# A change to a kernel

A Trainium2 kernel in raw Bass. Each change is traced through the code before it is run; then its result is given, and at the end why.

## The inputs

From the reference program:

~~~python
kernel_name = 'mk_seq_postln_d1_jaxref_r8_2f11e6'
_drawn_inputs = setup_inputs
def setup_inputs(seed: int=0):
    np.random.seed(seed)
    _w = jnp.asarray
    def _L0_attn_setup():
        import jax, jax.numpy as jnp
        import numpy as np
        EMBED = 128
        WIN = 128
        NUM_HEADS = 16
        HQ = 16
        HKV = 4
        HEAD_DIM = EMBED // NUM_HEADS
        G = HQ // HKV
        key = jax.random.key(seed)
        k = jax.random.split(key, 5)
        B, S = (1, 256)
        x = jax.random.normal(k[0], (B, S, EMBED), dtype=jnp.float32)
        Wq = jax.random.normal(k[1], (HQ * HEAD_DIM, EMBED), dtype=jnp.float32) * 0.02
        Wk = jax.random.normal(k[2], (HKV * HEAD_DIM, EMBED), dtype=jnp.float32) * 0.02
        Wv = jax.random.normal(k[3], (HKV * HEAD_DIM, EMBED), dtype=jnp.float32) * 0.02
        Wo = jax.random.normal(k[4], (EMBED, HQ * HEAD_DIM), dtype=jnp.float32) * 0.02
        return {'x': x, 'Wq': Wq, 'Wk': Wk, 'Wv': Wv, 'Wo': Wo}
    _L0_attn_in = _L0_attn_setup()
    def _L0_ffn_setup():
        import jax, jax.numpy as jnp
        import numpy as np
        TOP_K = 2
        key = jax.random.key(seed)
        ks = jax.random.split(key, 5)
        B, T, D, E, F = (2, 256, 128, 8, 256)
        scale_d = 1.0 / np.sqrt(D)
        scale_f = 1.0 / np.sqrt(F)
        return {'x': jax.random.normal(ks[0], (B, T, D), jnp.float32), 'kernel_router_DE': jax.random.normal(ks[1], (D, E), jnp.float32) * scale_d, 'kernel_gating_EDF': jax.random.normal(ks[2], (E, D, F), jnp.float32) * scale_d, 'kernel_up_EDF': jax.random.normal(ks[3], (E, D, F), jnp.float32) * scale_d, 'kernel_down_EFD': jax.random.normal(ks[4], (E, F, D), jnp.float32) * scale_f}
    _L0_ffn_in = _L0_ffn_setup()
    _d = {'L0_attn_x': _L0_attn_in['x'], 'L0_attn_Wq': _L0_attn_in['Wq'], 'L0_attn_Wk': _L0_attn_in['Wk'], 'L0_attn_Wv': _L0_attn_in['Wv'], 'L0_attn_Wo': _L0_attn_in['Wo'], 'L0_ffn_kernel_router_DE': _L0_ffn_in['kernel_router_DE'], 'L0_ffn_kernel_gating_EDF': _L0_ffn_in['kernel_gating_EDF'], 'L0_ffn_kernel_up_EDF': _L0_ffn_in['kernel_up_EDF'], 'L0_ffn_kernel_down_EFD': _L0_ffn_in['kernel_down_EFD']}
    _x0 = _d['L0_attn_x']
    _d['L0_attn_x'] = jax.random.normal(jax.random.fold_in(jax.random.key(seed), 1), (2, 2048, 128), dtype=_x0.dtype)
    del _x0
    return _d
def setup_inputs(seed=0):
    import zlib
    import numpy as np
    out = dict(_drawn_inputs(seed))
    spreads = {}
    factors = {'L0_attn_Wq': 8.0, 'L0_attn_Wk': 8.0, 'L0_attn_Wv': 2.886}
    for name, (base, spread) in spreads.items():
        noise = np.random.default_rng([zlib.crc32(name.encode()), seed]).standard_normal(out[name].shape)
        drawn = base * np.exp(spread * noise) if base else spread * noise
        out[name] = jnp.asarray(drawn.astype(out[name].dtype))
    for name, factor in factors.items():
        out[name] = (out[name] * factor).astype(out[name].dtype)
    return out
~~~

## The kernel

This version passes the check below. Parts that the changes do not touch are left out, as marked.

~~~python
from contextlib import ExitStack
import numpy as np
import concourse.bass as bass
from concourse import mybir
F32 = mybir.dt.float32
F32R = mybir.dt.float32r
BF16 = mybir.dt.bfloat16
I32 = mybir.dt.int32
ALU = mybir.AluOpType
ACT = mybir.ActivationFunctionType
AX = mybir.AxisListType
P = 128
D = 128
SEQ = 2048
NB = 2
TOK = NB * SEQ
NT = TOK // P
TPS = SEQ // P
KV, G, HD = 4, 4, 8
C = 32
CH = P // C
QC = P
TC = CH * QC
NU = 9
E, F = 8, 256
FH = F // P
SCALE = 1.0 / float(np.sqrt(np.float32(HD)))
BIG = 1e30
EPS = 1e-5
NG = NT // 4
NH = E * FH
LN_OPS = 15
LN2_OPS = 23
RT_OPS = 23
RSQRT_SEED = 0x5F3759DF
C_ID, C_FLAG, C_REV, C_MASK = 0, P, P + NT, P + NT + E
C_END = C_MASK + 6 * P
ONE_Q, A_LEFT, A_RIGHT, ONE_K, B_LEFT, B_RIGHT, BLOCK = 0, 1, 2, 3, 4, 5, 6
A_UNITS = [(0, 0), (0, 1), (1, 0), (2, 0), (3, 0), (1, 1), (2, 1), (3, 1), None]
def attention_moe(nc, x, xT, wq, wk, wv, wo, wr, wg, wu, wd, consts, kx_rows, blocks, out, v_scr, att_scr):
    with ExitStack() as ctx:
        def sb(name, shape, dt=F32):
            return ctx.enter_context(nc.sbuf_tensor(name, shape, dt))
        def pb(name):
            return ctx.enter_context(nc.psum_tensor(name, [P, 512], F32))
        def sem(name):
            return ctx.enter_context(nc.semaphore(name))
        cst = sb("cst", [P, C_END])
        blk = sb("blk", [P, KV])
        ident = cst[:, C_ID:C_ID + P]
        mask = sb("mask", [C, 6, P], BF16)
# ... lines 52 to 61 left out
        kt = sb("kt", [96, P], F32R)
        kx = sb("kx", [P, 4, CH, KV, C], F32R)
        vn = sb("vn", [P, 2, KV * HD])
        vx = sb("vx", [P, 4, CH, KV, HD + 1])
        probs = sb("probs", [P, 2, NU, TC])
        mp = sb("mp", [P, 3, CH, KV])
        nm = sb("nm", [P, CH, KV])
        rden = sb("rden", [P, CH * KV])
        att = sb("att", [P, 2, CH, KV * HD])
        attn = sb("attn", [P, 2, P])
        attT = sb("attT", [P, P])
        st6 = sb("st6", [P, 4, 6])
        mv = sb("mv", [P, 4, 2])
# ... lines 75 to 77 left out
        rt = sb("rt", [P, 8, 4, E])
# ... lines 79 to 88 left out
        def rt_v(i):
            return rt[:, i]
        pA = [pb("pA0"), pb("pA1")]
        pB = [pb("pB0"), pb("pB1")]
        pW = pb("pW")
        pQ = pb("pQ")
        pM = pb("pM")
        pO = pb("pO")
# ... lines 97 to 101 left out
        s_ones = sem("s_ones")
# ... lines 103 to 111 left out
        v_copied = sem("v_copied")
# ... lines 113 to 121 left out
        m_in_q = sem("m_in_q")
        b_psum = sem("b_psum")
        exp_done = sem("exp_done")
        pv_done = sem("pv_done")
        den_done = sem("den_done")
        att_done = sem("att_done")
        att_out = sem("att_out")
        att_in = sem("att_in")
        attT_psum = sem("attT_psum")
        attT_done = sem("attT_done")
        y_psum = sem("y_psum")
        z_done = sem("z_done")
# ... lines 134 to 142 left out
        rt_ops = sem("rt_ops")
# ... lines 144 to 152 left out
        def has(t):
            return not isinstance(t, int) or 0 <= t < NT
        def wait(eng, s, n):
            if not isinstance(n, int) or n > 0:
                eng.wait_ge(s, n)
        def upto(n):
            return min(n, NT) if isinstance(n, int) else n
        FIRST, LOOP0, LOOPS, LAST = -2, 6, 5, NT + 6
        def steps(eng, step):
            def group(s, c):
                n = (s - c) // 4
                return n if (s - c) % 4 == 0 and 0 <= n < NG else None
# ... lines 165 to 174 left out
        def _(sp):
            sp.dma_start(xt[:].rearrange("p s t -> p (s t)"), xT[:, 0:4 * P]).then_inc(s_x0, 16)
            for dst, src in ((wk_sb, wk), (wv_sb, wv), (wq_sb, wq), (blk, blocks), (cst, consts), (wo_sb, wo),
                             (wr_sb, wr)):
                sp.dma_start(dst[:], src).then_inc(s_cst, 16)
            sp.dma_start(probs[96:P, 1, 0:4, :], kx_rows).then_inc(s_kxr, 16)
            sp.dma_start(z[:], x.rearrange("(t p) d -> p t d", p=P)).then_inc(s_z, 16)
            sp.dma_start(raw[:, 0, :], wg[:, 0:1024]).then_inc(s_raw[0], 16)
            sp.dma_start(raw[:, 1, :], wg[:, 1024:2048]).then_inc(s_raw[1], 16)
            sp.dma_start(wd_sb[:], wd).then_inc(s_wd, 16)
            sp.wait_ge(s_zero, 2)
            x_tiles = xT.rearrange("d (n t) -> d n t", t=P)
            def value(n):
                return n if isinstance(n, int) else sp.snap(sp.to_reg(n))
            def step(s, j, ln, tr, rt):
                x4, f, v, k = s + 5, s - 2, s + 1, s + 2
                x_used, x_before, at_x = value(s + 2), value(16 * (x4 - 4)), value(x4)
                att_ready, att_landed, attn_used = value(f + 1), value(16 * f + 16), value(f - 1)
                v_landed, vx_used, vx_before, v_ready = value(16 * v + 16), value(v - 2), value(64 * v), value(k + 1)
                at_f, at_v, at_k = value(f), value(v), value(k)
                if has(x4) and (not isinstance(x4, int) or x4 >= 4):
                    wait(sp, q_psum, x_used)
                    wait(sp, xt_in, x_before)
                    sp.dma_start(xt[:, (j + 1) % 4, :], x_tiles[:, bass.ds(at_x, 1), :].rearrange(
                        "d o t -> d (o t)")).then_inc(xt_in, 16)
                if has(f):
                    wait(sp, att_done, att_ready)
                    sp.dma_start(att_scr[bass.ds(at_f, 1)].rearrange("o (c r) e -> r (o c) e", c=CH),
                                 att[:, (j - 2) % 2]).then_inc(att_out, 16)
                    wait(sp, att_out, att_landed)
                    wait(sp, attT_psum, attn_used)
                    sp.dma_start(attn[:, (j - 2) % 2, :],
                                 att_scr[bass.ds(at_f, 1)].rearrange("o (t g) e -> t (o g e)", g=G)).then_inc(att_in, 16)
                if has(v):
                    wait(sp, v_out, v_landed)
                    wait(sp, pv_done, vx_used)
                    wait(sp, v_in, vx_before)
                    for h in range(KV):
                        sp.dma_start(
                            vx[h * C:(h + 1) * C, (j + 1) % 4, :, h, 0:HD],
                            v_scr[bass.ds(at_v, 1)].rearrange("o (c k) e -> k (o c) e", k=C)[:, :, h * HD:(h + 1) * HD],
                        ).then_inc(v_in, 16)
                if has(k):
                    wait(sp, v_copied, v_ready)
                    sp.dma_start(v_scr[bass.ds(at_k, 1)].rearrange("o t e -> t (o e)"),
                                 vn[:, j % 2, :]).then_inc(v_out, 16)
                if isinstance(s, int) and s in (0, 1):
                    sp.wait_ge(s_split, 2 * s + 2)
                    sp.dma_start(raw[:, s, :], wu[:, s * 1024:(s + 1) * 1024]).then_inc(s_raw[2 + s], 16)
            steps(sp, step)
            with sp.Fori(0, NG) as b:
                sp.wait_ge(ln2_ops, b * LN2_OPS + LN2_OPS)
                sp.dma_start(out.rearrange("(t p) d -> p t d", p=P)[:, bass.ds(b * 4, 4), :],
                             z[:, bass.ds(b * 4, 4), :]).then_inc(s_out, 16)
            sp.wait_ge(s_out, 16 * NG)
        @block.gpsimd
        def _(pool):
            pool.memset(kx[:].bitcast(F32), 0.0).then_inc(s_zero, 1)
            pool.memset(vx[:], 0.0).then_inc(s_zero, 1)
            pool.wait_ge(s_zero, 2)
            for h in range(KV):
                pool.memset(vx[h * C:(h + 1) * C, :, :, h, HD], 1.0).then_inc(s_ones, 1)
            pool.wait_ge(s_cst, 16 * 7)
            def step(s, j, ln, tr, rt):
                k = s + 2
                if has(k):
                    shape = [96, CH, KV, C]
                    wait(pool, k_lo, k + 1)
                    wait(pool, b_psum, NU * (k - 2))
                    pool.tensor_tensor(
                        kx[0:96, (j + 2) % 4],
                        kt[:].bitcast(F32).rearrange("p (c o k) -> p c o k", c=CH, o=1).broadcast_to(shape),
                        blk[0:96, :].rearrange("p (a v b) -> p a v b", a=1, b=1).broadcast_to(shape),
                        ALU.mult).then_inc(k_spread, 1)
                if isinstance(s, int) and 0 <= s < 4:
                    hi, lo = ((gh, gl), (uh, ul))[s // 2]
                    cols = slice((s % 2) * 1024, (s % 2 + 1) * 1024)
                    pool.wait_ge(s_raw[s], 16)
                    pool.tensor_copy(hi[:, cols], raw[:, s % 2, :]).then_inc(s_split, 1)
                    pool.wait_ge(s_split, 2 * s + 1)
                    pool.tensor_tensor(lo[:, cols], raw[:, s % 2, :], hi[:, cols].bitcast(F32),
                                       ALU.subtract).then_inc(s_split, 1)
                if tr is not None:
                    wait(pool, ln_ops, tr * LN_OPS + LN_OPS)
                    pool.tensor_copy(z[:, bass.ds(tr * 4, 4), :], x1s[:]).then_inc(x1_kept, 1)
            steps(pool, step)
        @block.tensor
        def _(pe):
            kx_cols = kx[:].rearrange("p s c v k -> p (s c v k)")
            def scores_a(a, j, u):
                pa = pA[(j + 1 + u) % 2]
                qs = (j + 1) % 4
                if u == 0:
                    wait(pe, q_lo, a + 1)
                    wait(pe, k_spread, a + 1)
                if u == 1:
                    wait(pe, k_spread, upto(a + 2))
                wait(pe, a_max, NU * a + u - 1)
                def keys(qc, i, i1, at):
                    while i < i1:
                        slot = (qs - 1 + i // CH) % 4
                        run = CH - i % CH
                        if slot < 3:
                            run += CH
                        n = min(i1 - i, run)
                        c0 = slot * CH + i % CH
                        mm = pe.matmul(pa[:, at:at + n * QC], q[:, qs, qc * QC:(qc + 1) * QC],
                                       kx_cols[:, c0 * QC:(c0 + n) * QC],
                                       start=True, stop=True, skip_group_check=True)
                        at += n * QC
                        i += n
                    return mm
                def edge(which, at):
                    return pe.matmul(pa[:, at:at + QC], mask[:, ONE_Q, :], mask[:, which, :],
                                     start=False, stop=True, skip_group_check=True)
                if A_UNITS[u] is None:
                    for qc in range(CH):
                        keys(qc, qc + 8, qc + 9, qc * QC)
                        mm = edge(A_RIGHT, qc * QC)
                elif A_UNITS[u][1] == 0:
                    qc = A_UNITS[u][0]
                    keys(qc, qc, qc + 1, 0)
                    edge(A_LEFT, 0)
                    mm = keys(qc, qc + 1, qc + 4, QC)
                else:
                    qc = A_UNITS[u][0]
                    mm = keys(qc, qc + 4, qc + 8, 0)
                mm.then_inc(a_psum, 1)
            def scores_b(s, j, u):
                bank = pB[(j + u) % 2]
                if u == 0:
                    wait(pe, m_in_q, s + 1)
                wait(pe, exp_done, NU * s + u - 1)
                def keys(i, qa, qb):
                    return pe.matmul(bank[:, qa * QC:qb * QC],
                                     kx[:, (j - 1 + i // CH) % 4, i % CH].rearrange("p v k -> p (v k)"),
                                     q[:, j, qa * QC:qb * QC], start=True, stop=True, skip_group_check=True)
                def edge(which, qc):
                    return pe.matmul(bank[:, qc * QC:(qc + 1) * QC], mask[:, ONE_K, :], mask[:, which, :],
                                     start=False, stop=True, skip_group_check=True)
                mm = keys(u, 0, min(u + 1, CH))
                if u < CH:
                    mm = edge(B_LEFT, u)
                if u == NU - 1:
                    mm = edge(B_RIGHT, 0)
                if u + 1 < CH:
                    keys(u + NU, u + 1, CH)
                    mm = edge(B_RIGHT, u + 1)
                mm.then_inc(b_psum, 1)
            def values(p, j, first, last):
                w = KV * (HD + 1)
                for n in range(first, last):
                    qc, u = divmod(n, NU)
                    if n == 0:
                        wait(pe, exp_done, NU * p + NU)
                        v_tiles = upto(p + 2)
                        wait(pe, v_in, v_tiles * 64)
                        wait(pe, att_done, p)
                    i = u if u >= qc else u + NU
                    mm = pe.matmul(pO[:, qc * w:(qc + 1) * w],
                                   probs[:, (j - 1) % 2, u, qc * QC:(qc + 1) * QC],
                                   vx[:, (j - 2 + i // CH) % 4, i % CH].rearrange("p v e -> p (v e)"),
                                   start=(u == 0), stop=(u == NU - 1), skip_group_check=True)
                if last == CH * NU:
                    mm.then_inc(pv_done, 1)
            share = [0, 0, 5, 10, 15, 20, 24, 28, 32, CH * NU]
            def step(s, j, ln, tr, rt):
                k = s + 2
                if s == FIRST if isinstance(s, int) else False:
                    pe.wait_ge(s_cst, 16 * 7)
                    pe.wait_ge(s_x0, 16)
                    pe.wait_ge(s_ones, KV)
                    pe.wait_ge(s_const, 2)
                if has(k):
                    xk = xt[:, (j + 2) % 4, :]
                    if not isinstance(k, int) or k >= 4:
                        wait(pe, xt_in, 16 * (k - 3))
                    wait(pe, v_copied, k)
                    wait(pe, z_done, s - 3)
                    pe.matmul(pW[0:96, 0:P], wk_sb[:], xk, start=True, stop=True, skip_group_check=True)
                    pe.matmul(pW[:, P:P + KV * HD], xk, wv_sb[:], start=True, stop=True,
                              skip_group_check=True).then_inc(kv_psum, 1)
                    wait(pe, q_lo, k)
                    if rt is not None:
                        wait(pe, x1T_done, rt + 1)
                    for g in range(G):
                        mm = pe.matmul(pQ[:, g * P:(g + 1) * P], wq_sb[:, g, :], xk, start=True, stop=True,
                                       skip_group_check=True)
                    mm.then_inc(q_psum, 1)
                if has(s):
                    wait(pe, nm_done, s + 1)
                    wait(pe, m_in_q, s)
                    if rt is not None:
                        wait(pe, rt_ops, rt * RT_OPS + 2)
                    for qc in range(CH):
                        mm = pe.transpose(pM[0:KV, qc * QC:(qc + 1) * QC], nm[:, qc, :], ident)
                    mm.then_inc(m_psum, 1)
                f = s - 3
                for u in range(NU):
                    if has(s + 1):
                        scores_a(s + 1, j, u)
                    if has(s):
                        scores_b(s, j, u)
                    if has(s - 1) and share[u] < share[u + 1]:
                        values(s - 1, j, share[u], share[u + 1])
                    if has(f) and u == 1:
                        wait(pe, att_in, 16 * f + 16)
                        wait(pe, v_copied, upto(k + 1))
                        wait(pe, z_done, f)
                        pe.transpose(pW[:, 256:384], attn[:, (j - 3) % 2, :], ident).then_inc(attT_psum, 1)
                    if has(f) and u == 4:
                        wait(pe, attT_done, f + 1)
                        pe.matmul(pW[:, 384:512], attT[:], wo_sb[:], start=True, stop=True,
                                  skip_group_check=True).then_inc(y_psum, 1)
                    if tr is not None and u == 2:
                        wait(pe, ln_ops, tr * LN_OPS + LN_OPS)
                        wait(pe, q_lo, upto(s + 3))
                        for t in range(4):
                            mm = pe.transpose(pQ[:, t * P:(t + 1) * P], x1s[:, t, :], ident)
                        mm.then_inc(x1T_psum, 1)
                    if tr is not None and u == 5:
                        wait(pe, x1T_done, tr + 1)
                        wait(pe, m_in_q, upto(s + 1))
                        for t in range(4):
                            mm = pe.matmul(pM[:, t * E:(t + 1) * E], x1T[:, t * P:(t + 1) * P], wr_sb[:],
                                           start=True, stop=True, skip_group_check=True)
                        mm.then_inc(lg_psum, 1)
            steps(pe, step)
            pe.wait_ge(s_split, 8)
            pe.wait_ge(s_wd, 16)
            pe.wait_ge(a_max, NU * NT)
            pe.wait_ge(exp_done, NU * NT)
            pe.wait_ge(z_done, NT)
            pe.wait_ge(x1T_done, NG)
            def gate_up(b, n):
                cols = slice(n * P, (n + 1) * P)
                xs = bass.ds(b * TC, TC)
                def product(bank, hi, lo):
                    pe.matmul(bank[:], hi[:, cols], x1h[:, xs], start=True, stop=False)
                    pe.matmul(bank[:], hi[:, cols], x1l[:, xs], start=False, stop=False)
                    return pe.matmul(bank[:], lo[:, cols], x1h[:, xs], start=False, stop=True)
                wait(pe, sg_done, b * NH + (n - 1))
                wait(pe, h_done, b * NH + (n - 1))
                product(pA[n % 2], gh, gl).then_inc(g_psum, 1)
                product(pB[n % 2], uh, ul).then_inc(u_psum, 1)
            def down(b, e):
                bank = (pW, pQ)[e % 2]
                wait(pe, h_done, b * NH + (FH * e + FH))
                wait(pe, acc_done, b * E + (e - 1))
                for t in range(4):
                    for f in range(FH):
                        n = FH * e + f
                        mm = pe.matmul(bank[:, t * P:(t + 1) * P], hid[:, n % 4, t * P:(t + 1) * P],
                                       wd_sb[:, n, :], start=(f == 0), stop=(f == FH - 1), skip_group_check=True)
                mm.then_inc(d_psum, 1)
            def experts(b, before):
                wait(pe, x1l_done, b + 1)
                for n in range(NH):
                    gate_up(b, n)
                    if n % 2 and n >= 3:
                        down(b, (n - 3) // 2)
                    if n == 1 and before is not None:
                        down(before, E - 1)
# ... lines 438 to 442 left out
        def _(act):
# ... lines 444 to 450 left out
            def step(s, j, ln, tr, rt):
                k = s + 2
                if has(k):
                    wait(act, kv_psum, k + 1)
                    wait(act, k_spread, k)
                    act.activation(kt[:], pW[0:96, 0:P], ACT.Copy).then_inc(k_hi, 1)
                    wait(act, q_psum, k + 1)
                    wait(act, b_psum, NU * (k - 3))
                    act.activation(q[:, (j + 2) % 4, :].rearrange("p (t g) -> p g t", g=G),
                                   pQ[:].rearrange("p (g t) -> p g t", g=G), ACT.Identity,
                                   bias=cst[:, bass.ds(k + C_FLAG, 1)], scale=SCALE).then_inc(q_hi, 1)
                if has(s):
                    wait(act, m_psum, s + 1)
                    act.activation(q[96:96 + KV, j, :], pM[0:KV, :], ACT.Copy).then_inc(m_in_q, 1)
                f = s - 3
                for u in range(NU):
                    if has(s):
                        wait(act, b_psum, NU * s + u + 1)
                        if u == 0:
                            wait(act, pv_done, s - 1)
                        act.activation(probs[:, j % 2, u, :], pB[(j + u) % 2][:], ACT.Exp).then_inc(exp_done, 1)
                    if has(f) and u == 1:
                        wait(act, attT_psum, f + 1)
                        wait(act, y_psum, f)
                        act.copy(attT[:], pW[:, 256:384]).then_inc(attT_done, 1)
                    if tr is not None and u == 2:
                        wait(act, x1T_psum, tr + 1)
                        wait(act, lg_psum, tr)
                        wait(act, x1l_done, tr)
                        act.copy(x1T[:], pQ[:]).then_inc(x1T_done, 1)
                        wait(act, x1T_done, tr + 1)
                        act.copy(x1h[:, bass.ds(tr * TC, TC)], x1T[:]).then_inc(x1h_done, 1)
                    if rt is not None and u == 0:
                        wait(act, rt_ops, rt * RT_OPS + 2)
                        act.activation(rt_v(1), rt_v(0), ACT.Exp).then_inc(rt_exp, 1)
                    if rt is not None and u == 6:
                        wait(act, rt_ops, rt * RT_OPS + 17)
                        act.activation(rs[:, 7, :], rs[:, 6, :], ACT.Exp).then_inc(rt_exp, 1)
            steps(act, step)
# ... lines 490 to 495 left out
        def _(dve):
# ... lines 497 to 510 left out
            def normalise(dst, t, i, sem_inc):
                dve.tensor_scalar(dst, tile(t), mv[:, i, 0:1], nw[:, 1, i:i + 1], ALU.subtract,
                                  ALU.mult).then_inc(sem_inc, 1)
            def tile(t):
                return z[:, bass.ds(t, 1), :].rearrange("p o d -> p (o d)")
            def ln_op(g, n):
                if n == 0:
                    wait(dve, mv_done, g * 4 + 4)
                wait(dve, ln_ops, g * LN_OPS + n)
                if n < 11:
                    rsqrt_op(n, mv[:, :, 1], ln_ops)
                else:
                    if n == 11:
                        wait(dve, x1_kept, g)
                        wait(dve, x1T_psum, g)
                    normalise(x1s[:, n - 11, :], g * 4 + (n - 11), n - 11, ln_ops)
            def each(v):
                return v.rearrange("p (t o) -> p t o", o=1).broadcast_to([P, 4, E])
            def rt_op(g, n):
# ... lines 530 to 540 left out
                def largest(dst, src):
                    return dve.tensor_reduce(dst, src, AX.X, ALU.max)
# ... lines 543 to 586 left out
                else:
                    op = dve.tensor_tensor(wt[:, bass.ds(g * 4, 4), :], one1, one2, ALU.add)
                op.then_inc(rt_ops, 1)
            dve.wait_ge(s_z, 16)
            def step(s, j, ln, tr, rt):
                w = s - 2
                if has(w):
                    o = pO[:, 0:CH * KV * (HD + 1)].rearrange("p (n e) -> p n e", e=HD + 1)
                    wait(dve, pv_done, w + 1)
                    wait(dve, att_done, w)
                    dve.reciprocal(rden[:], o[:, :, HD]).then_inc(den_done, 1)
                    wait(dve, den_done, w + 1)
                    wait(dve, att_out, 16 * (w - 1))
                    dve.tensor_tensor(att[:, (j - 2) % 2].rearrange("p c (h d) -> p (c h) d", d=HD), o[:, :, 0:HD],
                                      rden[:].rearrange("p (n o) -> p n o", o=1).broadcast_to([P, CH * KV, HD]),
                                      ALU.mult).then_inc(att_done, 1)
                k = s + 2
                if has(k):
                    wait(dve, k_hi, k + 1)
                    dve.tensor_tensor(kt[64:96, :], pW[64:96, 0:P], kt[64:96, :].bitcast(F32),
                                      ALU.subtract).then_inc(k_lo, 1)
                    wait(dve, v_out, 16 * (k - 1))
                    dve.tensor_copy(vn[:, j % 2, :], pW[:, P:P + KV * HD]).then_inc(v_copied, 1)
                    wait(dve, q_hi, k + 1)
                    ql = q[32:64, (j + 2) % 4, :].rearrange("p (t g) -> p g t", g=G)
                    dve.scalar_tensor_tensor(ql, pQ[32:64, :].rearrange("p (g t) -> p g t", g=G), SCALE,
                                             ql.bitcast(F32), ALU.mult, ALU.subtract).then_inc(q_lo, 1)
                a = s + 1
                f = s - 3
                for u in range(NU):
                    if has(f) and u == 6:
                        wait(dve, z_done, f + 1)
                    if has(f) and u == 7:
                        wait(dve, st_done, f + 1)
                    if has(a):
                        pa = pA[(j + 1 + u) % 2]
                        wait(dve, a_psum, NU * a + u + 1)
                        if u == 0:
                            wait(dve, nm_done, a)
# ... lines 626 to 629 left out
                            qc, half = A_UNITS[u]
                            dve.tensor_reduce(mp[:, half, qc], pa[:].rearrange("p (i v k) -> p v i k", v=KV, k=C),
                                              AX.XY, ALU.max).then_inc(a_max, 1)
                    if ln is not None and u < 8:
                        for n in range(2 * u, min(2 * u + 2, LN_OPS)):
                            ln_op(ln, n)
                    if rt is not None:
                        for n in range(2 + (7 * u + 2) // 3, 2 + (7 * (u + 1) + 2) // 3):
                            if n < RT_OPS:
                                rt_op(rt, n)
                    if tr is not None and u == 4:
                        wait(dve, x1h_done, tr + 1)
                        dve.tensor_tensor(x1l[:, bass.ds(tr * TC, TC)], x1T[:],
                                          x1h[:, bass.ds(tr * TC, TC)].bitcast(F32), ALU.subtract).then_inc(x1l_done, 1)
                    if tr is not None and u == 7:
                        rt_op(tr, 0)
                        rt_op(tr, 1)
                    if has(f) and u == 5:
                        wait(dve, y_psum, f + 1)
                        dve.tensor_tensor(tile(f), pW[:, 384:512], tile(f), ALU.add).then_inc(z_done, 1)
                    if has(f) and u == 6:
                        dve.bn_stats(st6[:, (j - 3) % 4, :], tile(f)).then_inc(st_done, 1)
                    if has(f) and u == 7:
                        dve.bn_aggr(mv[:, (j - 3) % 4, :], st6[:, (j - 3) % 4, :]).then_inc(mv_done, 1)
                if has(a):
                    wait(dve, a_max, NU * a + NU)
                    wait(dve, m_psum, a)
                    dve.tensor_reduce(nm[:], mp[:].rearrange("p n c v -> p c v n"), AX.X, ALU.max,
                                      negate=True).then_inc(nm_done, 1)
            steps(dve, step)
            dve.wait_ge(pv_done, NT)
            dve.wait_ge(x1_kept, NG)
            def hidden(b, n):
                dve.wait_ge(sg_done, b * NH + (n + 1))
                dve.wait_ge(u_psum, b * NH + (n + 1))
                wait(dve, d_psum, b * E + ((n - 4) // 2 + 1))
                dve.tensor_tensor(hid[:, n % 4, :], sg[:, n % 2, :], pB[n % 2][:], ALU.mult).then_inc(h_done, 1)
            def accumulate(b, e):
                bank = (pW, pQ)[e % 2]
                dve.wait_ge(d_psum, b * E + (e + 1))
                wait(dve, acc_done, b * E + e)
                for t in range(4):
                    op = dve.scalar_tensor_tensor(
                        tile(b * 4 + t), bank[:, t * P:(t + 1) * P],
                        wt[:, bass.ds(b * 4 + t, 1), e], tile(b * 4 + t), ALU.mult, ALU.add)
                op.then_inc(acc_done, 1)
            def ln2_op(b, n):
                if n >= 8:
                    wait(dve, ln2_ops, b * LN2_OPS + n)
                if n < 4:
                    dve.bn_stats(st6[:, n, :], tile(b * 4 + n)).then_inc(ln2_ops, 1)
                elif n < 8:
                    dve.bn_aggr(mv[:, n - 4, :], st6[:, n - 4, :]).then_inc(ln2_ops, 1)
                elif n < 19:
                    rsqrt_op(n - 8, mv[:, :, 1], ln2_ops)
                else:
                    normalise(tile(b * 4 + (n - 19)), b * 4 + (n - 19), n - 19, ln2_ops)
# ... lines 687 to 731 left out
    kx_rows = np.zeros((C, 4, CH, KV, C), np.float32)
# ... lines 733 to 736 left out
    blocks = np.zeros((P, KV), np.float32)
# ... lines 738 to 740 left out
def kernel(L0_attn_x, L0_attn_Wq, L0_attn_Wk, L0_attn_Wv, L0_attn_Wo, L0_ffn_kernel_router_DE,
# ... lines 742 to 746 left out
    wq = np.zeros((D, G, P), np.float32)
    wq[:, :, 0:96] = np.broadcast_to(w_q, (D, G, 3, KV * HD)).reshape(D, G, 96)
    w_k = np.asarray(L0_attn_Wk).T.reshape(D, 1, KV * HD)
    cst, kx_rows, blocks = constants()
# ... lines 751 to 767 left out
    ins = [nc.dram_tensor(n, a.shape, mybir.dt.from_np(a.dtype), kind="ExternalInput").ap() for n, a in arrays.items()]
    out = nc.dram_tensor("out", (TOK, D), F32, kind="ExternalOutput").ap()
    v_scr = nc.dram_tensor("v_scr", (NT, P, KV * HD), F32, kind="Internal").ap()
    att_scr = nc.dram_tensor("att_scr", (NT, P * CH, KV * HD), F32, kind="Internal").ap()
    attention_moe(nc, *ins, out, v_scr, att_scr)
    r = run_bass_kernel_spmd(nc, [arrays], core_ids=[0])
    return r.results[0]["out"].reshape(NB, SEQ, D)
~~~

## The check

Each version is built for the chip and then run in the instruction-level simulator with its race detector on. The run must end, and the outputs must be finite and agree with the reference within bounds. A version can fail by a data race, a semaphore race, a deadlock, NaN or inf, wrong values, a read of memory that it has not written, or a refusal by the build. The simulator fills memory that was never written with NaN and refuses most reads of bytes that still belong to an earlier tile. The race detector takes semaphore waits and drains, with what follows from them, as order. Queue order serves between TensorE's matmuls and transposes, except in the row-tile case below; on another engine it does not order a compute instruction's write after an earlier compute instruction's read, whatever the distance. It also counts as data races, when nothing orders them, two engines on one PSUM bank and 32-partition quadrant, reads included; two matmuls from different row tiles of one tiling mode into one bank and quadrant; and two Pool instructions in which different Q7 cores both read or both write the same 16 partitions, the cores being counted from each operand's start partition. A wait on an engine's compute instruction covers its earlier compute instructions. Most reads of SBUF or PSUM bytes last written under another tensor's name are refused, padding included.

## Change 1, to the kernel above

~~~diff
--- before.py
+++ after.py
@@ -19,6 +19,7 @@
 KV, G, HD = 4, 4, 8
 C = 32
 CH = P // C
+VW = 64
 QC = P
 TC = CH * QC
 NU = 9
@@ -37,7 +38,7 @@
 C_END = C_MASK + 6 * P
 ONE_Q, A_LEFT, A_RIGHT, ONE_K, B_LEFT, B_RIGHT, BLOCK = 0, 1, 2, 3, 4, 5, 6
 A_UNITS = [(0, 0), (0, 1), (1, 0), (2, 0), (3, 0), (1, 1), (2, 1), (3, 1), None]
-def attention_moe(nc, x, xT, wq, wk, wv, wo, wr, wg, wu, wd, consts, kx_rows, blocks, out, v_scr, att_scr):
+def attention_moe(nc, x, xT, wq, wk, wv, wo, wr, wg, wu, wd, consts, kx_rows, blocks, out, v_scr):
     with ExitStack() as ctx:
         def sb(name, shape, dt=F32):
             return ctx.enter_context(nc.sbuf_tensor(name, shape, dt))
@@ -62,13 +63,14 @@
         kt = sb("kt", [96, P], F32R)
         kx = sb("kx", [P, 4, CH, KV, C], F32R)
         vn = sb("vn", [P, 2, KV * HD])
-        vx = sb("vx", [P, 4, CH, KV, HD + 1])
+        vx = sb("vx", [P, 4, CH, VW])
+        vx_e = vx[:, :, :, 0:KV * (HD + 1)].rearrange("p s c (v e) -> p s c v e", v=KV)
         probs = sb("probs", [P, 2, NU, TC])
         mp = sb("mp", [P, 3, CH, KV])
         nm = sb("nm", [P, CH, KV])
-        rden = sb("rden", [P, CH * KV])
-        att = sb("att", [P, 2, CH, KV * HD])
-        attn = sb("attn", [P, 2, P])
+        oT = sb("oT", [P, 2 * QC])
+        rden = sb("rden", [P // 2, G, 2, KV])
+        att = sb("att", [P // 2, 2, G, KV, HD])
         attT = sb("attT", [P, P])
         st6 = sb("st6", [P, 4, 6])
         mv = sb("mv", [P, 4, 2])
@@ -123,10 +125,10 @@
         b_psum = sem("b_psum")
         exp_done = sem("exp_done")
         pv_done = sem("pv_done")
+        oT_done = sem("oT_done")
+        o_psum = sem("o_psum")
         den_done = sem("den_done")
         att_done = sem("att_done")
-        att_out = sem("att_out")
-        att_in = sem("att_in")
         attT_psum = sem("attT_psum")
         attT_done = sem("attT_done")
         y_psum = sem("y_psum")
@@ -187,31 +189,22 @@
             def value(n):
                 return n if isinstance(n, int) else sp.snap(sp.to_reg(n))
             def step(s, j, ln, tr, rt):
-                x4, f, v, k = s + 5, s - 2, s + 1, s + 2
+                x4, v, k = s + 5, s + 1, s + 2
                 x_used, x_before, at_x = value(s + 2), value(16 * (x4 - 4)), value(x4)
-                att_ready, att_landed, attn_used = value(f + 1), value(16 * f + 16), value(f - 1)
                 v_landed, vx_used, vx_before, v_ready = value(16 * v + 16), value(v - 2), value(64 * v), value(k + 1)
-                at_f, at_v, at_k = value(f), value(v), value(k)
+                at_v, at_k = value(v), value(k)
                 if has(x4) and (not isinstance(x4, int) or x4 >= 4):
                     wait(sp, q_psum, x_used)
                     wait(sp, xt_in, x_before)
                     sp.dma_start(xt[:, (j + 1) % 4, :], x_tiles[:, bass.ds(at_x, 1), :].rearrange(
                         "d o t -> d (o t)")).then_inc(xt_in, 16)
-                if has(f):
-                    wait(sp, att_done, att_ready)
-                    sp.dma_start(att_scr[bass.ds(at_f, 1)].rearrange("o (c r) e -> r (o c) e", c=CH),
-                                 att[:, (j - 2) % 2]).then_inc(att_out, 16)
-                    wait(sp, att_out, att_landed)
-                    wait(sp, attT_psum, attn_used)
-                    sp.dma_start(attn[:, (j - 2) % 2, :],
-                                 att_scr[bass.ds(at_f, 1)].rearrange("o (t g) e -> t (o g e)", g=G)).then_inc(att_in, 16)
                 if has(v):
                     wait(sp, v_out, v_landed)
                     wait(sp, pv_done, vx_used)
                     wait(sp, v_in, vx_before)
                     for h in range(KV):
                         sp.dma_start(
-                            vx[h * C:(h + 1) * C, (j + 1) % 4, :, h, 0:HD],
+                            vx_e[h * C:(h + 1) * C, (j + 1) % 4, :, h, 0:HD],
                             v_scr[bass.ds(at_v, 1)].rearrange("o (c k) e -> k (o c) e", k=C)[:, :, h * HD:(h + 1) * HD],
                         ).then_inc(v_in, 16)
                 if has(k):
@@ -233,7 +226,7 @@
             pool.memset(vx[:], 0.0).then_inc(s_zero, 1)
             pool.wait_ge(s_zero, 2)
             for h in range(KV):
-                pool.memset(vx[h * C:(h + 1) * C, :, :, h, HD], 1.0).then_inc(s_ones, 1)
+                pool.memset(vx_e[h * C:(h + 1) * C, :, :, h, HD], 1.0).then_inc(s_ones, 1)
             pool.wait_ge(s_cst, 16 * 7)
             def step(s, j, ln, tr, rt):
                 k = s + 2
@@ -270,7 +263,7 @@
                 if u == 1:
                     wait(pe, k_spread, upto(a + 2))
                 wait(pe, a_max, NU * a + u - 1)
-                def keys(qc, i, i1, at):
+                def keys(qc, i, i1, at, start):
                     while i < i1:
                         slot = (qs - 1 + i // CH) % 4
                         run = CH - i % CH
@@ -280,25 +273,23 @@
                         c0 = slot * CH + i % CH
                         mm = pe.matmul(pa[:, at:at + n * QC], q[:, qs, qc * QC:(qc + 1) * QC],
                                        kx_cols[:, c0 * QC:(c0 + n) * QC],
-                                       start=True, stop=True, skip_group_check=True)
+                                       start=start, stop=True, skip_group_check=True)
+                        start = False
                         at += n * QC
                         i += n
                     return mm
-                def edge(which, at):
-                    return pe.matmul(pa[:, at:at + QC], mask[:, ONE_Q, :], mask[:, which, :],
-                                     start=False, stop=True, skip_group_check=True)
                 if A_UNITS[u] is None:
                     for qc in range(CH):
-                        keys(qc, qc + 8, qc + 9, qc * QC)
-                        mm = edge(A_RIGHT, qc * QC)
-                elif A_UNITS[u][1] == 0:
-                    qc = A_UNITS[u][0]
-                    keys(qc, qc, qc + 1, 0)
-                    edge(A_LEFT, 0)
-                    mm = keys(qc, qc + 1, qc + 4, QC)
+                        keys(qc, qc + 8, qc + 9, qc * QC, qc == 0)
+                    mm = pe.matmul(pa[:], mask[:, ONE_Q, :],
+                                   mask[:, A_RIGHT:A_RIGHT + 1, :].broadcast_to([C, CH, P]),
+                                   start=False, stop=True, skip_group_check=True)
                 else:
-                    qc = A_UNITS[u][0]
-                    mm = keys(qc, qc + 4, qc + 8, 0)
+                    qc, half = A_UNITS[u]
+                    mm = keys(qc, qc + 4 * half, qc + 4 * half + 4, 0, True)
+                    if half == 0:
+                        mm = pe.matmul(pa[:, 0:QC], mask[:, ONE_Q, :], mask[:, A_LEFT, :],
+                                       start=False, stop=True, skip_group_check=True)
                 mm.then_inc(a_psum, 1)
             def scores_b(s, j, u):
                 bank = pB[(j + u) % 2]
@@ -308,36 +299,39 @@
                 def keys(i, qa, qb):
                     return pe.matmul(bank[:, qa * QC:qb * QC],
                                      kx[:, (j - 1 + i // CH) % 4, i % CH].rearrange("p v k -> p (v k)"),
-                                     q[:, j, qa * QC:qb * QC], start=True, stop=True, skip_group_check=True)
+                                     q[:, j, qa * QC:qb * QC], start=(i == u), stop=True, skip_group_check=True)
                 def edge(which, qc):
                     return pe.matmul(bank[:, qc * QC:(qc + 1) * QC], mask[:, ONE_K, :], mask[:, which, :],
                                      start=False, stop=True, skip_group_check=True)
                 mm = keys(u, 0, min(u + 1, CH))
+                if u + 1 < CH:
+                    keys(u + NU, u + 1, CH)
                 if u < CH:
                     mm = edge(B_LEFT, u)
+                if u + 1 < CH:
+                    mm = edge(B_RIGHT, u + 1)
                 if u == NU - 1:
                     mm = edge(B_RIGHT, 0)
-                if u + 1 < CH:
-                    keys(u + NU, u + 1, CH)
-                    mm = edge(B_RIGHT, u + 1)
                 mm.then_inc(b_psum, 1)
+            PV = [[(0, 0, 1, 0), (0, 1, 2, NU)] + [(u, 0, 2, u) for u in range(1, NU)],
+                  [(0, 2, 4, NU), (1, 2, 4, 1 + NU), (2, 2, 3, 2), (2, 3, 4, 2 + NU)]
+                  + [(u, 2, 4, u) for u in range(3, NU)]]
             def values(p, j, first, last):
-                w = KV * (HD + 1)
                 for n in range(first, last):
-                    qc, u = divmod(n, NU)
                     if n == 0:
                         wait(pe, exp_done, NU * p + NU)
                         v_tiles = upto(p + 2)
                         wait(pe, v_in, v_tiles * 64)
-                        wait(pe, att_done, p)
-                    i = u if u >= qc else u + NU
-                    mm = pe.matmul(pO[:, qc * w:(qc + 1) * w],
-                                   probs[:, (j - 1) % 2, u, qc * QC:(qc + 1) * QC],
-                                   vx[:, (j - 2 + i // CH) % 4, i % CH].rearrange("p v e -> p (v e)"),
-                                   start=(u == 0), stop=(u == NU - 1), skip_group_check=True)
-                if last == CH * NU:
+                        wait(pe, oT_done, p)
+                    for half in range(2):
+                        u, qa, qb, i = PV[half][n]
+                        mm = pe.matmul(pO[half * VW:(half + 1) * VW, (qa - 2 * half) * QC:(qb - 2 * half) * QC],
+                                       vx[:, (j - 2 + i // CH) % 4, i % CH, :],
+                                       probs[:, (j - 1) % 2, u, qa * QC:qb * QC],
+                                       start=(n == 0), stop=(n == len(PV[0]) - 1), skip_group_check=True)
+                if last == len(PV[0]):
                     mm.then_inc(pv_done, 1)
-            share = [0, 0, 5, 10, 15, 20, 24, 28, 32, CH * NU]
+            share = [0, 0, 2, 3, 4, 5, 6, 7, 8, len(PV[0])]
             def step(s, j, ln, tr, rt):
                 k = s + 2
                 if s == FIRST if isinstance(s, int) else False:
@@ -351,6 +345,7 @@
                         wait(pe, xt_in, 16 * (k - 3))
                     wait(pe, v_copied, k)
                     wait(pe, z_done, s - 3)
+                    wait(pe, attT_done, s - 2)
                     pe.matmul(pW[0:96, 0:P], wk_sb[:], xk, start=True, stop=True, skip_group_check=True)
                     pe.matmul(pW[:, P:P + KV * HD], xk, wv_sb[:], start=True, stop=True,
                               skip_group_check=True).then_inc(kv_psum, 1)
@@ -364,13 +359,24 @@
                 if has(s):
                     wait(pe, nm_done, s + 1)
                     wait(pe, m_in_q, s)
+                    wait(pe, att_done, s - 2)
                     if rt is not None:
                         wait(pe, rt_ops, rt * RT_OPS + 2)
                     for qc in range(CH):
                         mm = pe.transpose(pM[0:KV, qc * QC:(qc + 1) * QC], nm[:, qc, :], ident)
                     mm.then_inc(m_psum, 1)
-                f = s - 3
+                f, w = s - 3, s - 2
                 for u in range(NU):
+                    if has(w) and u == 2:
+                        wait(pe, oT_done, w + 1)
+                        wait(pe, m_in_q, upto(s + 1))
+                        wait(pe, att_done, w)
+                        if rt is not None:
+                            wait(pe, rt_ops, rt * RT_OPS + 2)
+                    if has(w) and u == 5:
+                        wait(pe, att_done, w + 1)
+                        wait(pe, z_done, w)
+                        wait(pe, v_copied, upto(k + 1))
                     if has(s + 1):
                         scores_a(s + 1, j, u)
                     if has(s):
@@ -378,23 +384,29 @@
                     if has(s - 1) and share[u] < share[u + 1]:
                         values(s - 1, j, share[u], share[u + 1])
                     if has(f) and u == 1:
-                        wait(pe, att_in, 16 * f + 16)
+                        wait(pe, attT_done, f + 1)
                         wait(pe, v_copied, upto(k + 1))
-                        wait(pe, z_done, f)
-                        pe.transpose(pW[:, 256:384], attn[:, (j - 3) % 2, :], ident).then_inc(attT_psum, 1)
-                    if has(f) and u == 4:
-                        wait(pe, attT_done, f + 1)
                         pe.matmul(pW[:, 384:512], attT[:], wo_sb[:], start=True, stop=True,
                                   skip_group_check=True).then_inc(y_psum, 1)
-                    if tr is not None and u == 2:
+                    if has(w) and u == 2:
+                        for g in range(G):
+                            mm = pe.transpose(pM[0:P // 2, g * P:(g + 1) * P], oT[:, g::G], ident)
+                        mm.then_inc(o_psum, 1)
+                    if has(w) and u == 5:
+                        for half in range(2):
+                            mm = pe.transpose(pW[:, 256 + half * 64:320 + half * 64],
+                                              att[:, half].rearrange("p g v d -> p (g v d)"), ident[0:64, 0:64])
+                        mm.then_inc(attT_psum, 1)
+                    if tr is not None and u == 3:
                         wait(pe, ln_ops, tr * LN_OPS + LN_OPS)
                         wait(pe, q_lo, upto(s + 3))
                         for t in range(4):
                             mm = pe.transpose(pQ[:, t * P:(t + 1) * P], x1s[:, t, :], ident)
                         mm.then_inc(x1T_psum, 1)
-                    if tr is not None and u == 5:
+                    if tr is not None and u == 6:
                         wait(pe, x1T_done, tr + 1)
                         wait(pe, m_in_q, upto(s + 1))
+                        wait(pe, att_done, upto(s - 1))
                         for t in range(4):
                             mm = pe.matmul(pM[:, t * E:(t + 1) * E], x1T[:, t * P:(t + 1) * P], wr_sb[:],
                                            start=True, stop=True, skip_group_check=True)
@@ -462,18 +474,22 @@
                 if has(s):
                     wait(act, m_psum, s + 1)
                     act.activation(q[96:96 + KV, j, :], pM[0:KV, :], ACT.Copy).then_inc(m_in_q, 1)
-                f = s - 3
+                w = s - 2
+                if has(w):
+                    wait(act, pv_done, w + 1)
+                    wait(act, o_psum, w)
+                    act.copy(oT[:], pO[:, 0:2 * QC]).then_inc(oT_done, 1)
                 for u in range(NU):
                     if has(s):
                         wait(act, b_psum, NU * s + u + 1)
                         if u == 0:
                             wait(act, pv_done, s - 1)
                         act.activation(probs[:, j % 2, u, :], pB[(j + u) % 2][:], ACT.Exp).then_inc(exp_done, 1)
-                    if has(f) and u == 1:
-                        wait(act, attT_psum, f + 1)
-                        wait(act, y_psum, f)
+                    if has(w) and u == 6:
+                        wait(act, attT_psum, w + 1)
+                        wait(act, y_psum, w)
                         act.copy(attT[:], pW[:, 256:384]).then_inc(attT_done, 1)
-                    if tr is not None and u == 2:
+                    if tr is not None and u == 3:
                         wait(act, x1T_psum, tr + 1)
                         wait(act, lg_psum, tr)
                         wait(act, x1l_done, tr)
@@ -589,17 +605,6 @@
                 op.then_inc(rt_ops, 1)
             dve.wait_ge(s_z, 16)
             def step(s, j, ln, tr, rt):
-                w = s - 2
-                if has(w):
-                    o = pO[:, 0:CH * KV * (HD + 1)].rearrange("p (n e) -> p n e", e=HD + 1)
-                    wait(dve, pv_done, w + 1)
-                    wait(dve, att_done, w)
-                    dve.reciprocal(rden[:], o[:, :, HD]).then_inc(den_done, 1)
-                    wait(dve, den_done, w + 1)
-                    wait(dve, att_out, 16 * (w - 1))
-                    dve.tensor_tensor(att[:, (j - 2) % 2].rearrange("p c (h d) -> p (c h) d", d=HD), o[:, :, 0:HD],
-                                      rden[:].rearrange("p (n o) -> p n o", o=1).broadcast_to([P, CH * KV, HD]),
-                                      ALU.mult).then_inc(att_done, 1)
                 k = s + 2
                 if has(k):
                     wait(dve, k_hi, k + 1)
@@ -612,11 +617,11 @@
                     dve.scalar_tensor_tensor(ql, pQ[32:64, :].rearrange("p (g t) -> p g t", g=G), SCALE,
                                              ql.bitcast(F32), ALU.mult, ALU.subtract).then_inc(q_lo, 1)
                 a = s + 1
-                f = s - 3
+                f, w = s - 3, s - 2
                 for u in range(NU):
-                    if has(f) and u == 6:
+                    if has(f) and u == 4:
                         wait(dve, z_done, f + 1)
-                    if has(f) and u == 7:
+                    if has(f) and u == 5:
                         wait(dve, st_done, f + 1)
                     if has(a):
                         pa = pA[(j + 1 + u) % 2]
@@ -630,6 +635,20 @@
                             qc, half = A_UNITS[u]
                             dve.tensor_reduce(mp[:, half, qc], pa[:].rearrange("p (i v k) -> p v i k", v=KV, k=C),
                                               AX.XY, ALU.max).then_inc(a_max, 1)
+                    if has(w) and u == 2:
+                        o = pM[0:P // 2, :].rearrange("p (g h e) -> p g h e", g=G, h=2)
+                        wait(dve, o_psum, w + 1)
+                        wait(dve, att_done, w)
+                        dve.reciprocal(rden[:], o[:, :, :, HD:KV * (HD + 1):HD + 1]).then_inc(den_done, 1)
+                    if has(w) and u == 3:
+                        o = pM[0:P // 2, :].rearrange("p (g h e) -> p g h e", g=G, h=2)[:, :, :, 0:KV * (HD + 1)]
+                        wait(dve, den_done, w + 1)
+                        wait(dve, attT_psum, w)
+                        dve.tensor_tensor(
+                            att[:].rearrange("p h g v d -> p g h v d"),
+                            o.rearrange("p g h (v e) -> p g h v e", v=KV)[:, :, :, :, 0:HD],
+                            rden[:].rearrange("p g h (v o) -> p g h v o", o=1).broadcast_to([P // 2, G, 2, KV, HD]),
+                            ALU.mult).then_inc(att_done, 1)
                     if ln is not None and u < 8:
                         for n in range(2 * u, min(2 * u + 2, LN_OPS)):
                             ln_op(ln, n)
@@ -637,19 +656,19 @@
                         for n in range(2 + (7 * u + 2) // 3, 2 + (7 * (u + 1) + 2) // 3):
                             if n < RT_OPS:
                                 rt_op(rt, n)
-                    if tr is not None and u == 4:
+                    if tr is not None and u == 5:
                         wait(dve, x1h_done, tr + 1)
                         dve.tensor_tensor(x1l[:, bass.ds(tr * TC, TC)], x1T[:],
                                           x1h[:, bass.ds(tr * TC, TC)].bitcast(F32), ALU.subtract).then_inc(x1l_done, 1)
                     if tr is not None and u == 7:
                         rt_op(tr, 0)
                         rt_op(tr, 1)
-                    if has(f) and u == 5:
+                    if has(f) and u == 2:
                         wait(dve, y_psum, f + 1)
                         dve.tensor_tensor(tile(f), pW[:, 384:512], tile(f), ALU.add).then_inc(z_done, 1)
-                    if has(f) and u == 6:
+                    if has(f) and u == 4:
                         dve.bn_stats(st6[:, (j - 3) % 4, :], tile(f)).then_inc(st_done, 1)
-                    if has(f) and u == 7:
+                    if has(f) and u == 8:
                         dve.bn_aggr(mv[:, (j - 3) % 4, :], st6[:, (j - 3) % 4, :]).then_inc(mv_done, 1)
                 if has(a):
                     wait(dve, a_max, NU * a + NU)
@@ -768,7 +787,6 @@
     ins = [nc.dram_tensor(n, a.shape, mybir.dt.from_np(a.dtype), kind="ExternalInput").ap() for n, a in arrays.items()]
     out = nc.dram_tensor("out", (TOK, D), F32, kind="ExternalOutput").ap()
     v_scr = nc.dram_tensor("v_scr", (NT, P, KV * HD), F32, kind="Internal").ap()
-    att_scr = nc.dram_tensor("att_scr", (NT, P * CH, KV * HD), F32, kind="Internal").ap()
-    attention_moe(nc, *ins, out, v_scr, att_scr)
+    attention_moe(nc, *ins, out, v_scr)
     r = run_bass_kernel_spmd(nc, [arrays], core_ids=[0])
     return r.results[0]["out"].reshape(NB, SEQ, D)
~~~

### Trace

1. Diff in order.
- `VW`, signature, allocations: `vx` becomes [P,4,4,64] with view `vx_e`; `oT` [128,256] is new; `rden` [64,4,2,4] and `att` [64,2,4,4,8] are reshaped; `attn` goes.
- Semaphores: `oT_done`, `o_psum` added; `att_out`, `att_in` removed.
- SP: the two DRAM round-trip DMAs go; `v_in` writes through `vx_e`. Pool: ones written through `vx_e`.
- - `scores_a`, `scores_b`: one start per bank; in `scores_a` merged A_RIGHT edges. `values`: V stationary, output in two partition halves of `pO`.
- PE step: new waits, `oT` transposes into `pM`, `att` transposes into `pW`, router work one unit later.
- ACT: `oT` copy; `attT` copy at u=6; x1T at u=3.
- DVE: normalisation at u=2 and u=3 from `pM`; residual add at u=2; `bn_stats` at u=4, `bn_aggr` at u=8; x1l at u=5.
- `att_scr` is dropped from `kernel`.

2. Are padding columns 36..63 of `vx` written before PE reads them? `pool.memset(vx[:], 0.0)` covers all 64 columns; `pool.wait_ge(s_zero, 2)` precedes the ones. PE waits `s_ones` for KV, and SP waits `s_zero`. Rows 36..63 and 100..127 of `pO` therefore become zeros. Growth is 1792 B for `vx` and about 1 KiB for `oT`, partly offset.

3. `scores_a`, half 0: the first `keys` piece starts, clearing the bank bits in all quadrants; later pieces use start=False on clear columns. The Trainium skill's PSUM page says a matmul without `first_mm` overwrites where the bit is clear. The A_LEFT edge then adds on columns 0:128. The None unit starts only at qc=0, fills four disjoint column blocks, then one matmul of 4*128=512 columns adds A_RIGHT. Values match the old code.

4. `scores_b`, u=0: `keys(0,0,1)` starts; `keys(9,1,4)` overwrites columns 128:512; edges add to blocks 0 and 1. At u=3 one start covers all four blocks, then B_LEFT on 3. At u=8 B_RIGHT goes to block 0. No edge precedes its keys.

5. `PV` by hand against i = u if u >= qc else u+9. Half 0: qc 0 gets 0..8; qc 1 gets 9,1..8. Half 1: qc 2 gets 9,10,2,3..8; qc 3 gets 9,10,11,3..8. Both lists have 10 entries; `share` covers 0..10. Does start at n=0 in half 0 leave columns 128:256 stale? The bits of the whole bank on quadrants 0,1 are cleared, so n=1 overwrites them. Half 1 clears quadrants 2,3 only, and its first output is 256 wide. The halves use column positions 0 and 64 with full K, so they are not different row tiles.

6. Layout. `oT[:, g::G]` is [128,64]: 64 tokens of each half for one g. Its transpose is [64,128] with column half*64+9v+e. The denominator slice 8:36:9 gives 8,17,26,35. `att` transposes give attT row (g,v,d) and column half*64+t; the old `attn` row was g then v,d, so `wo_sb` still matches. `ident[0:64,0:64]` agrees with K=64.

7. The normalising `tensor_tensor` has logical free dims g,h,v,d. Is that too many for the engine? The Vector state page describes three 3-D patterns. Physically, input `o` has g stride 128 and h stride 64 with h count 2, merging to 8 steps of 64; output v,d merge to 32 contiguous; `rden` g,h,v merge to 32 with a zero step. Each fits three dims after merging. Nothing printed shows a refusal; whether the builder merges is the residual uncertainty. It has one PSUM input and one SBUF input, legal for VectorE.

8. `pO`: ACT reads after `pv_done` w+1; PE's next values wait `oT_done` p with p=s-1, exactly the copy for w=s-2. `oT` overwrite waits `o_psum` w. `rden` overwrite waits `att_done` w; `att` overwrite waits `attT_psum` w. At w=0 these skip and there is no predecessor.

9. `pM` has three users. Step s=10: head transposes wait `att_done` 8, covering DVE's read of tile 7. ACT reads, then u=2 transposes wait `m_in_q` 11 and `oT_done` 9. DVE reads at u=2,3 after `o_psum` 9. Router matmuls at u=6, in the steps that have them, wait `att_done` upto(s - 1), so tile w has been read. Logit reads by DVE are closed by `rt_ops` rt*23+2, repeated before u=2 for tail steps where has(s) is false.

10. `pW` at s=10: head matmuls wait `z_done` 7 and `attT_done` 8, covering DVE's add and ACT's copy of step 9. The y matmul at u=1 waits `v_copied`; that DVE copy follows `k_hi`, so ACT's read is included. At u=5 PE waits `z_done` 8, which is the add at DVE u=2, before writing columns 256:384. ACT copies after `attT_psum` 9. `attT` rewrite waits `y_psum` 8, met at PE u=1. DVE and ACT never read this bank unordered.

11. Can the new waits cycle? PE u=2 needs ACT's `oT` copy, which needs `pv_done` from the previous step and the head's `m_psum`. PE u=5 needs DVE u=3, which needs `o_psum` from PE u=2 and a_psum of units 0..3, already issued. DVE's add at u=2 needs `y_psum` from PE u=1. ACT u=6 needs PE u=5. Router: PE u=3, ACT u=3, DVE u=5, PE u=6 is a forward chain. Rt op work at u=6 needs ACT u=6 after PE u=5, also forward.

12. Tail: s=NT+1 handles w=NT-1, producing attT at u=6; s=NT+2 does f=NT-1 with `attT_done` NT. `v_copied` is capped by `upto`. FFN waits `z_done` NT before reusing `pW`, and `x1T_done` before `pQ`.

13. Is `mv` overwritten too early by the moved `bn_aggr`? It moves later, u=8, in the same step; LN ops finish at u=7 in unit order, and op 14 waits `ln_ops` covering op 13 and before. `bn_stats` follows `wait(dve, z_done, f + 1)` at u=4 and `bn_aggr` follows the `st_done` wait at u=5. The next group's n=0 waits `mv_done`. The group offsets in `steps` are partly left out; the shifts stay inside a step.

14. The riskiest new access is `pM` shared by row maxima, output transposes and logits; `wait(pe, att_done, upto(s - 1))` and the `m_in_q` wait close it. The four-dim DVE operand is the remaining build risk. The forecast is a pass.

Verdict before the run: it passes the check (chance of passing: 79 in 100).

### Result

The version passed the check.

## Why change 1 passed

A near version failed with a data race:

~~~text
PsumBankConflict: PSUM bank conflict (core 0): PE WRITE(pW) and the earlier Activation READ(pW) both use PSUM bank 4, partitions 0-31, and nothing orders them: the earlier instruction is Activation instruction #42 and engine PE is only synchronized with Activation instructions through #41.
Prior Instruction I-3240 : ACT TensorCopy wait:S[attT_psum]>=1 out=[dt.float32@attT_set:[[128, 128], [1, 128]]] in=[dt.float32@pW_set+256:[[512, 128], [1, 128]]]  update:S[attT_done]++1
[cut]
~~~

From that version to this one:

~~~diff
--- before.py
+++ after.py
@@ -346,4 +346,5 @@
                     wait(pe, v_copied, k)
                     wait(pe, z_done, s - 3)
+                    wait(pe, attT_done, s - 2)
                     pe.matmul(pW[0:96, 0:P], wk_sb[:], xk, start=True, stop=True, skip_group_check=True)
                     pe.matmul(pW[:, P:P + KV * HD], xk, wv_sb[:], start=True, stop=True,
@@ -367,4 +368,14 @@
                 f, w = s - 3, s - 2
                 for u in range(NU):
+                    if has(w) and u == 2:
+                        wait(pe, oT_done, w + 1)
+                        wait(pe, m_in_q, upto(s + 1))
+                        wait(pe, att_done, w)
+                        if rt is not None:
+                            wait(pe, rt_ops, rt * RT_OPS + 2)
+                    if has(w) and u == 5:
+                        wait(pe, att_done, w + 1)
+                        wait(pe, z_done, w)
+                        wait(pe, v_copied, upto(k + 1))
                     if has(s + 1):
                         scores_a(s + 1, j, u)
@@ -379,14 +390,8 @@
                                   skip_group_check=True).then_inc(y_psum, 1)
                     if has(w) and u == 2:
-                        wait(pe, oT_done, w + 1)
-                        wait(pe, m_in_q, upto(s + 1))
-                        wait(pe, att_done, w)
                         for g in range(G):
                             mm = pe.transpose(pM[0:P // 2, g * P:(g + 1) * P], oT[:, g::G], ident)
                         mm.then_inc(o_psum, 1)
                     if has(w) and u == 5:
-                        wait(pe, att_done, w + 1)
-                        wait(pe, z_done, w)
-                        wait(pe, v_copied, upto(k + 1))
                         for half in range(2):
                             mm = pe.transpose(pW[:, 256 + half * 64:320 + half * 64],
~~~

The easiest place to break is bank `pW`. The change moves `act.copy(attT[:], pW[:, 256:384])` to u=6 and puts its consumer, the `wo_sb` matmul, in the next step. The K/V head matmuls of that next step therefore come between them.

For tile 0 the copy runs at s=2. At s=3 the head waits `v_copied` 5, which step 2's early work satisfies, and `z_done` 0, which `wait` skips. Step 2's `scores_b` at u=8 waits `exp_done` 25. That is the u=6 exponential, the ACT instruction just before the copy.

The message fits: ACT I-3240, the TensorCopy on `attT_psum`>=1, is #42, and PE is synchronised only through #41. It does not name the PE write; the s=3 K/V matmul is likely. `wait(pe, attT_done, s - 2)` demands 1 there.

The columns differ, but the message's rule counts the whole bank and 32-partition quadrant. The PSUM page says the same and reports the hardware error on trn2.

In the earlier kernel, PE waited `attT_done` f+1 at u=4 of the same step, before the next head. The chip was not run.

The trace in hindsight. Step 10 decided it: at s=10 "head matmuls wait `z_done` 7 and `attT_done` 8", which covers the add of tile 6 and the copy of tile 7, both from step 9. Step 14 ranked `pM` as the riskiest access, while the near version broke on `pW`.

Step 7's doubt over the four free dimensions is settled for this build and simulator by the pass. Steps 9, 11 and 13 lean partly on `steps` and `rt_op`, whose bodies are partly left out.

To carry over. When a PSUM read moves late in a pipelined step and its consumer moves to the next step, check every write to that bank and 32-partition quadrant issued between them, at any columns, for a wait that covers the read, with real counts for the first tile.
